# A change to a kernel

A Trainium2 kernel in Tile. Each change is traced through the code before it is run; then its result is given, and at the end why.

## The inputs

From the reference program:

~~~python
kernel_name = 'mk_flamingo_gated_d1_seqx_r2_88a314'
~~~

The reference program's inputs, by name, type and shape:

~~~text
x: float32 [4, 2048, 512]
ctx_1024: float32 [4, 128, 512]
g_xattn: float32 [1]
g_ffn: float32 [1]
L0_xattn_Wq: float32 [512, 512]
L0_xattn_bq: float32 [512]
L0_xattn_Wk: float32 [512, 512]
L0_xattn_bk: float32 [512]
L0_xattn_Wv: float32 [512, 512]
L0_xattn_bv: float32 [512]
L0_ffn_Wr: float32 [512, 8]
L0_ffn_br: float32 [8]
L0_ffn_W1: float32 [8, 512, 2048]
L0_ffn_b1: float32 [8, 2048]
L0_ffn_W2: float32 [8, 2048, 512]
L0_ffn_b2: float32 [8, 512]
~~~

## The kernel

This version passes the check below. Parts that the changes do not touch are left out, as marked.

~~~python
from contextlib import ExitStack
import numpy as np
import concourse.bacc as bacc
import concourse.bass as bass
import concourse.tile as tile
from concourse import mybir
from concourse.bass_utils import run_bass_kernel_spmd
from concourse.masks import make_identity
F32 = mybir.dt.float32
I32 = mybir.dt.int32
AF = mybir.ActivationFunctionType
ALU = mybir.AluOpType
AX = mybir.AxisListType
PSUM = bass.MemoryType.PSUM
DRAM = bass.MemoryType.DRAM
P = 128
EPS = 1e-5
BLOCKS = ((0, 0), (1, 0), (1, 1), (0, 1))
RIGHT = {1: 0, 2: 1, 3: 2, 7: 3, 4: 4, 5: 5, 6: 6}
FIRST, LAST = {1: 0, 2: 1, 7: 2, 6: 3}, {3: 0, 4: 1, 5: 2}
LEFT = {1: 0, 7: 1, 2: 2, 4: 3, 5: 4, 6: 5, 3: 6}
def layouts(i):
    x, cx = i["x"], i["ctx_1024"]
    B, N, H = x.shape
    KC, NB = H // P, N // (4 * P)
    W1, W2 = i["L0_ffn_W1"], i["L0_ffn_W2"]
    E, _, FF = W1.shape
    w1 = W1.reshape(E, 2, 2, P, 2, 2, 2, 2, P)
    w2 = W2.reshape(E, 2, 2, 2, 2, P, 2, 2 * P)
    w1 = np.stack(
        [
            np.stack([w1[:, j, v, :, :, l, m].transpose(0, 2, 3, 1, 4) for v, m in BLOCKS], 4)
            for j, l in BLOCKS
        ],
        4,
    )
    w2 = np.stack([w2[:, :, j, :, :, :, l].transpose(0, 1, 2, 4, 3, 5) for j, l in BLOCKS], 4)
    def inner(w):
        return w.reshape(KC, P, -1).transpose(1, 0, 2)
    def columns(v):
        return v.reshape(-1, P).T
    return {
        "x": x,
        "xT": x.reshape(B, NB, P, 4, KC, P).transpose(0, 1, 5, 4, 3, 2),
        "cxT": cx.reshape(B, -1, KC, P).transpose(3, 0, 2, 1),
        "g_x": i["g_xattn"],
        "g_f": i["g_ffn"],
        "WqT": inner(i["L0_xattn_Wq"].T),
        "Wk": inner(i["L0_xattn_Wk"]),
        "Wv": inner(i["L0_xattn_Wv"]),
        "bqk": np.concatenate([columns(i["L0_xattn_bq"]), columns(i["L0_xattn_bk"])], 1),
        "bv": i["L0_xattn_bv"],
        "Wr": inner(i["L0_ffn_Wr"]),
        "br": i["L0_ffn_br"],
        "W1": w1,
        "b1": i["L0_ffn_b1"].reshape(E, -1, P).transpose(0, 2, 1),
        "W2": w2,
        "b2": i["L0_ffn_b2"],
    }
def flamingo(tc, ctx, x, xT, cxT, g_x, g_f, WqT, Wk, Wv, bqk, bv, Wr, br, W1, b1, W2, b2, out):
    nc = tc.nc
    B, N, H = x.shape
    S = cxT.shape[3]
    E, FF = W1.shape[0], b1.shape[2] * P
    KC, FC = H // P, FF // P
    TB = 4 * P
    NBLK = N // TB
    NF = N // (2 * TB)
    Q = 2 * P
    assert S == P and H == 512 and FF == 2048
    def pool(name, bufs, stack=ctx, **kw):
        return stack.enter_context(tc.tile_pool(name=name, bufs=bufs, **kw))
    const = pool("const", 1)
    small = pool("small", 2)
    dram = pool("dram", 1, space=DRAM)
    def rows(t, b, blk):
        return t[b, blk * TB : (blk + 1) * TB, :].rearrange("(p s) h -> p s h", s=4)
    ident = const.tile([P, P], F32, name="ident")
    make_identity(nc, ident)
    mhalf = const.tile([P, 4], F32, name="mhalf")
    nc.gpsimd.memset(mhalf, -0.5)
    gx = const.tile([P, 1], F32, name="gx")
    gf = const.tile([P, 1], F32, name="gf")
    wr = const.tile([P, KC, E], F32, name="wr")
    brb = const.tile([P, E], F32, name="brb")
    cq = const.tile([P, B * S], F32, name="cq")
    bqk_t = const.tile([P, 2 * KC], F32, name="bqk_t")
# ... lines 88 to 96 left out
    iota_e = const.tile([P, E], F32, name="iota_e")
    ii = small.tile([P, E], I32, tag="iota", name="ii")
    nc.gpsimd.iota(ii, [[1, E]], base=0, channel_multiplier=0)
    nc.vector.tensor_copy(iota_e, ii)
    x1d, y1d, z2d, Md, Vd = {}, {}, {}, {}, {}
    W1d, W2d = {}, {}
    for b in range(B):
        Md[b] = dram.tile([P, KC, S], F32, name=f"Md_{b}")
        Vd[b] = dram.tile([P, H], F32, name=f"Vd_{b}")
        for blk in range(NBLK):
            x1d[b, blk] = dram.tile([P, 4, H], F32, name=f"x1d_{b}_{blk}")
            y1d[b, blk] = dram.tile([P, 4, H], F32, name=f"y1d_{b}_{blk}")
            z2d[b, blk] = dram.tile([P, KC, TB], F32, name=f"z2d_{b}_{blk}")
        for fh in range(2):
            first_half = b == 0 and fh == 0
            for lo, n in [(i, 1) for i in range(7)] if first_half else ((0, 2), (2, 2), (4, 2), (6, 1)):
                for ab, k in (("A", 4), ("B", 3)):
                    d = dram.tile([P, n, 2, k, P], F32, name=f"W1d_{b}{fh}{lo}{ab}")
                    for i in range(n):
                        W1d[b, fh, lo + i, ab] = (d, i)
            for p in range(3, 7):
                W2d[b, fh, p] = dram.tile([P, 4, Q], F32, name=f"W2d_{b}_{fh}_{p}")
    zsum = {}
    MV = {}
    def attention(b, blk, pools):
        xp, xTp, wk, ps_t, ps_a = pools
        def wait(n):
            for _ in range(n):
                yield
        Mb, Vb = MV[b]
        xt = xp.tile([P, 4, H], F32, tag="x", name=f"x_{b}_{blk}")
        nc.sync.dma_start(xt, rows(x, b, blk))
        yield
        xTt = xTp.tile([P, KC, TB], F32, tag="xT", name=f"xT_{b}_{blk}")
        nc.sync.dma_start(xTt, xT[b, blk].rearrange("p c t q -> p c (t q)"))
        yield from wait(5)
        def statistics():
            mv = small.tile([P, 4, 2], F32, tag="mv", name="mv", bufs=4)
            for t in range(4):
                st = small.tile([P, 6], F32, tag="st", name="st", bufs=4)
                nc.vector.bn_stats(st, xt[:, t, :])
                nc.vector.bn_aggr(mv[:, t, :], st)
                yield
            rstd = small.tile([P, 4], F32, tag="rstd", name="rstd", bufs=4)
            ve = small.tile([P, 4], F32, tag="ve", name="ve", bufs=4)
            nc.vector.tensor_scalar(ve, mv[:, :, 1], EPS, None, ALU.add)
            nc.gpsimd.tensor_tensor(rstd, ve, mhalf, ALU.pow)
            yield
            return mv, rstd
        _, rstd = yield from statistics()
        psc = ps_a.tile([P, 4, S], F32, tag="pa", name="psc")
        sc = wk.tile([P, 4, S], F32, tag="wk", name="sc")
# ... lines 149 to 163 left out
        nmax = small.tile([P, 4], F32, tag="nmax", name="nmax", bufs=4)
        ssum = small.tile([P, 4], F32, tag="ssum", name="ssum", bufs=4)
# ... lines 166 to 175 left out
        pp = ps_t.tile([P, TB], F32, tag="pt", name="pp")
# ... lines 177 to 179 left out
        pT = wk.tile([P, TB], F32, tag="wk", name="pT")
        nc.scalar.copy(pT, pp)
        coef = small.tile([P, 4], F32, tag="coef", name="coef", bufs=4)
        nc.vector.reciprocal(coef, ssum)
        nc.vector.tensor_scalar(coef, coef, gx, None, ALU.mult)
        yield
        pav = {}
        for t in range(5):
            if t < 4:
                ps, tag = ((ps_a, "pa"), (ps_t, "pt"))[t % 2]
                pav[t] = ps.tile([P, H], F32, tag=tag, name="pav")
                nc.tensor.matmul(
                    pav[t], lhsT=pT[:, t * P : (t + 1) * P], rhs=Vb, start=True, stop=True
                )
            if t == 3:
                nc.sync.dma_start(x1d[b, blk][:, 0:2, :], xt[:, 0:2, :])
            if t:
                nc.vector.scalar_tensor_tensor(
                    xt[:, t - 1, :], pav[t - 1], coef[:, t - 1 : t], xt[:, t - 1, :],
                    ALU.mult, ALU.add,
                )
            yield
        mv, rstd = yield from statistics()
        nc.sync.dma_start(x1d[b, blk][:, 2:4, :], xt[:, 2:4, :])
        yield from wait(2)
        shift = small.tile([P, 4], F32, tag="shift", name="shift", bufs=4)
        nc.vector.scalar_tensor_tensor(shift, mv[:, :, 0], -1.0, rstd, ALU.mult, ALU.mult)
        yield
        z = xt
        for t in range(4):
            nc.scalar.activation(
                z[:, t, :], xt[:, t, :], AF.Identity,
                bias=shift[:, t : t + 1], scale=rstd[:, t : t + 1],
            )
            yield
        yield
        if blk == 0:
            zsum[b] = small.tile([P, KC, NBLK], F32, tag="zsum", name=f"zsum_{b}", bufs=2)
        zT = xTp.tile([P, KC, TB], F32, tag="xT", name=f"zT_{b}_{blk}")
        pt = {}
        for kc in range(KC + 1):
            if kc < KC:
                ps, tag = ((ps_t, "pt"), (ps_a, "pa"))[kc % 2]
                pt[kc] = ps.tile([P, TB], F32, tag=tag, name="pt")
                for t in range(4):
                    nc.tensor.transpose(
                        pt[kc][:, t * P : (t + 1) * P], z[:, t, kc * P : (kc + 1) * P], ident
                    )
            if kc:
                nc.scalar.activation(
                    zT[:, kc - 1, :], pt[kc - 1], AF.Copy,
                    accum_out=zsum[b][:, kc - 1, blk : blk + 1],
                )
            yield
        yield
        nc.sync.dma_start(z2d[b, blk], zT)
        yield
    with ExitStack() as first:
        sp = pool("setup", 1, first)
        pools = (
            pool("x0", 4, first), pool("xT0", 5, first), pool("wk0", 6, first),
            pool("ps_t0", 3, first, space=PSUM), pool("ps_a0", 3, first, space=PSUM),
        )
        ps_k = pool("ps_k", 2, first, space=PSUM)
        M0 = sp.tile([P, KC, S], F32, name="M0")
        V0 = sp.tile([P, H], F32, name="V0")
        MV[0] = (M0, V0)
        ctxT0 = sp.tile([P, 1, KC, S], F32, name="ctxT0")
        ctxTr = sp.tile([P, B - 1, KC, S], F32, name="ctxTr")
        w = {name: sp.tile([P, KC, H], F32, name=f"w{name}") for name in ("k", "q", "v")}
        nc.sync.dma_start(ctxT0, cxT[:, 0:1])
        nc.sync.dma_start(w["k"], Wk)
        nc.sync.dma_start(w["q"], WqT)
        bvb = sp.tile([P, H], F32, name="bvb")
        with nc.allow_non_contiguous_dma(reason="bias"):
            nc.scalar.dma_start(bvb, bv.partition_broadcast(P))
        bqb = sp.tile([P, KC, P], F32, name="bqb")
        nc.vector.tensor_copy(bqb, bqk_t[:, 0:KC].unsqueeze(2).to_broadcast([P, KC, P]))
        streams = [attention(0, blk, pools) for blk in range(NBLK)]
# ... lines 259 to 261 left out
        for m in range(KC):
            st = small.tile([P, 6], F32, tag="st", name="st", bufs=4)
            mq = small.tile([P, 2], F32, tag="mq", name="mq", bufs=2)
# ... lines 265 to 269 left out
        def keys(cT, n, KT, M, pc_out):
            for m in range(KC):
                pk = ps_k.tile([P, n, S], F32, tag="pk", name="pk")
                for kc in range(KC):
                    nc.tensor.matmul(
                        pk, lhsT=w["k"][:, kc, m * P : (m + 1) * P], rhs=cT[:, :, kc, :],
                        start=kc == 0, stop=kc == KC - 1,
                    )
                nc.vector.tensor_scalar(
                    KT[:, m, :], pk.rearrange("p n s -> p (n s)"), bqk_t[:, KC + m : KC + m + 1],
                    None, ALU.add,
                )
            for kc in range(KC):
                pm = ps_k.tile([P, n, S], F32, tag="pk", name="pm")
                for m in range(KC):
                    nc.tensor.matmul(
                        pm, lhsT=w["q"][:, m, kc * P : (kc + 1) * P], rhs=KT[:, m, :],
                        start=m == 0, stop=m == KC - 1,
                    )
                nc.scalar.copy(M(kc), pm)
            pc = ps_k.tile([P, n * S], F32, tag="pk", name="pc")
            for m in range(KC):
                nc.tensor.matmul(
                    pc, lhsT=bqb[:, m, :], rhs=KT[:, m, :], start=m == 0, stop=m == KC - 1
                )
            nc.scalar.copy(pc_out, pc)
        def values(cT, V):
            pv = ps_k.tile([P, H], F32, tag="pk", name="pv")
            for kc in range(KC):
                nc.tensor.matmul(
                    pv, lhsT=cT[:, kc, :], rhs=w["v"][:, kc, :], start=kc == 0, stop=kc == KC - 1
                )
            nc.vector.tensor_tensor(V, pv, bvb, ALU.add)
        KT0 = sp.tile([P, KC, S], F32, name="KT0")
        keys(ctxT0, 1, KT0, lambda kc: M0[:, kc : kc + 1, :], cq[:, 0:S])
        values(ctxT0[:, 0], V0)
        live = list(streams)
        skew = 10
        step = 0
        while any(live):
            for i, g in enumerate(live):
                if g is not None and step >= skew * i and next(g, StopIteration) is StopIteration:
                    live[i] = None
            step += 1
        KTr = sp.tile([P, KC, (B - 1) * S], F32, name="KTr")
        Ms = sp.tile([P, B - 1, KC, S], F32, name="Ms")
        keys(ctxTr, B - 1, KTr, lambda kc: Ms[:, :, kc, :], cq[:, S : B * S])
        Vs = sp.tile([P, B - 1, H], F32, name="Vs")
        for b in range(1, B):
            values(ctxTr[:, b - 1], Vs[:, b - 1, :])
            nc.scalar.dma_start(Md[b], Ms[:, b - 1, :, :])
            nc.scalar.dma_start(Vd[b], Vs[:, b - 1, :])
    mvp = pool("mvp", 1)
    pools = (
        pool("xp", 1), pool("xTp", 1), pool("wk", 2),
        pool("ps_t", 1, space=PSUM), pool("ps_a", 1, space=PSUM),
    )
    ps_a = pools[4]
    ps_f = pool("ps_f", 6, space=PSUM)
    wp = pool("wp", 7)
    stp = pool("stp", 1)
    hp = pool("hp", 1)
    xrp = pool("xrp", 1)
    rp = pool("rp", 1)
    cp_ = pool("cp", 4)
    s7p = pool("s7p", 2)
    zp = pool("zp", 1)
    expert = {}
    def route(b):
        zm = small.tile([P, KC], F32, tag="zm", name="zm")
        nc.vector.tensor_reduce(zm, zsum[b], AX.X, ALU.add)
        nc.vector.tensor_scalar(zm, zm, 1.0 / N, None, ALU.mult)
        zb = pools[2].tile([P, KC, P], F32, tag="wk", name="zb")
        nc.vector.tensor_copy(zb, zm.unsqueeze(2).to_broadcast([P, KC, P]))
        yield
        pr = ps_a.tile([P, E], F32, tag="pa", name="pr")
        for kc in range(KC):
            nc.tensor.matmul(
                pr, lhsT=zb[:, kc, :], rhs=wr[:, kc, :], start=kc == 0, stop=kc == KC - 1
            )
        sc = small.tile([P, E], F32, tag="rsc", name="rsc")
        nc.vector.tensor_tensor(sc, pr, brb, ALU.add)
        top = small.tile([P, 1], F32, tag="top", name="top")
        nc.vector.tensor_reduce(top, sc, AX.X, ALU.max)
        key = small.tile([P, E], F32, tag="key", name="key")
        nc.vector.tensor_scalar(key, sc, top, float(E), ALU.is_lt, ALU.mult)
        nc.vector.tensor_tensor(key, key, iota_e, ALU.add)
        e = small.tile([P, 1], F32, tag="e", name="e")
        nc.vector.tensor_reduce(e, key, AX.X, ALU.min)
        ei = small.tile([P, 1], I32, tag="ei", name="ei")
        nc.vector.tensor_copy(ei, e)
        ev = nc.sync.value_load(ei[0:1, 0:1], min_val=0, max_val=E - 1)
        b1T = small.tile([P, FC], F32, tag="b1T", name="b1T", bufs=2)
        with nc.allow_non_contiguous_dma(reason="bias"):
            nc.sync.dma_start(b1T, b1[bass.ds(ev, 1)].rearrange("e p c -> p (e c)"))
        expert[b] = [ev, b1T, None]
        yield
    def bias2_load(b):
        b2g = small.tile([P, H], F32, tag="b2g", name="b2g", bufs=1)
        with nc.allow_non_contiguous_dma(reason="bias"):
            nc.sync.dma_start(b2g, b2[bass.ds(expert[b][0], 1), :].to_broadcast([P, H]))
        expert[b][2] = b2g
    def bias2(b):
        b2g = expert[b][2]
        nc.vector.tensor_scalar(b2g, b2g, gf, None, ALU.mult)
    def outer_sums(eng, base, tt, ops=(0, 1, 2, 3)):
        b11, b21, b22, b12 = (base[:, i] for i in range(4))
        t4, t1, t2 = (tt[:, i] for i in range(3))
        for i in ops:
            o, l, r = ((t1, b12, b11), (t2, b22, t1), (t4, b21, t2), (b12, b22, b12))[i]
            eng.tensor_tensor(o, l, r, ALU.subtract)
            yield
    def inner_sums(eng, b, fh, pc, src, lo, n, slot, kinds="AB"):
        new = stp.tile([P, 2, 4, P], F32, tag="new", name="new", bufs=2)
        b11, b21, b22, b12 = (src[:, lo : lo + n, i, :] for i in range(4))
        t3, t2, t4, t1 = (new[:, 0:n, i, :] for i in range(4))
        for o, l, r in ((t1, b12, b11), (t2, b22, t1), (t4, b21, t2), (t3, b22, b12)):
            eng.tensor_tensor(o, l, r, ALU.subtract)
            yield
        da, db = (W1d[b, fh, slot, ab][0] for ab in "AB")
        for d, at, t in (
            (da, 0, src[:, lo : lo + n, 0:2, :]), (da, 2, new[:, 0:n, 0:2, :]),
            (db, 0, src[:, lo : lo + n, 2:3, :]), (db, 1, new[:, 0:n, 2:4, :]),
        ):
            if (d is da and "A" in kinds) or (d is db and "B" in kinds):
                later(d[:, :, pc, at : at + t.shape[2], :], t)
    stores = []
    AGE = 3
    def later(dst, src):
        stores.append([AGE, dst, src])
    def flush():
        for _, dst, src in stores:
            nc.sync.dma_start(dst, src)
        stores.clear()
    def older():
        for x in stores:
            x[0] -= 1
        while stores and stores[0][0] < 0:
            _, dst, src = stores.pop(0)
            nc.sync.dma_start(dst, src)
    def settle(n):
        for _ in range(n):
            older()
            yield
    def w1_base(b, fh, pc, t):
        nc.sync.dma_start(
            t, W1[bass.ds(expert[b][0], 1), fh, pc].rearrange("e p o i c -> p (e o) i c")
        )
    def stage_w1(b, fh, eng):
        for pc in range(2):
            flush()
            base = stp.tile([P, 4, 4, P], F32, tag="base", name="base")
            tt = stp.tile([P, 3, 4, P], F32, tag="tt", name="tt")
            w1_base(b, fh, pc, base)
            yield from settle(6)
            for _ in outer_sums(eng, base, tt):
                yield from settle(1)
            for src, lo, n, slot in ((base, 0, 2, 0), (base, 2, 2, 2), (tt, 0, 2, 4), (tt, 2, 1, 6)):
                for _ in inner_sums(eng, b, fh, pc, src, lo, n, slot):
                    yield from settle(1)
            yield from settle(AGE + 1)
    def stage_w1_first(eng):
        base = [hp.tile([P, 4, 4, P], F32, tag=f"h{i}", name=f"base{i}") for i in (11, 12)]
        tt = [hp.tile([P, 3, 4, P], F32, tag=f"h{i}", name=f"tt{i}") for i in (21, 22)]
        for pc in range(2):
            w1_base(0, 0, pc, base[pc])
        def source(m, pc):
            i = RIGHT[m]
            return base[pc][:, i] if i < 4 else tt[pc][:, i - 4]
        def part(m, kind):
            t = ring_tile(kind)
            for pc in range(2):
                b11, b21, b22, b12 = (source(m, pc)[:, i, :] for i in range(4))
                if kind == "A":
                    t1 = hp.tile([P, 4, Q], F32, tag=f"s{pc + 1}", name="t1")[:, 0, 0:P]
                    eng.tensor_tensor(t1, b12, b11, ALU.subtract)
                    eng.tensor_tensor(t[:, pc, 3, :], b22, t1, ALU.subtract)
                    eng.tensor_tensor(t[:, pc, 2, :], b22, b12, ALU.subtract)
                    nc.scalar.copy(t[:, pc, 0:2, :], source(m, pc)[:, 0:2, :])
                else:
                    a = Wt[0, "A", ORDER.index(m)]
                    eng.tensor_tensor(t[:, pc, 2, :], b12, b11, ALU.subtract)
                    eng.tensor_tensor(t[:, pc, 1, :], b21, a[:, pc, 3, :], ALU.subtract)
                    nc.scalar.copy(t[:, pc, 0, :], b22)
            d, at = W1d[0, 0, RIGHT[m], kind]
            nc.sync.dma_start(d[:, at], t)
            Wt[0, kind, ORDER.index(m)] = t
            ring["issued"] += 1
        part(1, "A")
        part(2, "A")
        part(1, "B")
        for pc in range(2):
            for _ in outer_sums(eng, base[pc], tt[pc]):
                pass
        part(6, "A")
        part(2, "B")
        part(7, "A")
        part(6, "B")
        for m in (7, 5, 4, 3):
            i = RIGHT[m]
            for pc in range(2):
                src, lo = (base[pc], i) if i < 4 else (tt[pc], i - 4)
                for _ in inner_sums(eng, 0, 0, pc, src, lo, 1, i, "B" if m == 7 else "AB"):
                    pass
                flush()
    def stage_w2(b, fh, eng):
        for kp in range(2):
            flush()
            base = stp.tile([P, 4, 2 * Q], F32, tag="base", name="base2")
            tt = stp.tile([P, 3, 2 * Q], F32, tag="tt", name="tt2")
            nc.sync.dma_start(
                base, W2[bass.ds(expert[b][0], 1), fh, kp].rearrange("e p o k c -> p (e o) (k c)")
            )
            yield from settle(6)
            for _ in outer_sums(eng, base, tt):
                yield from settle(1)
            for p in range(3, 7):
                src = base[:, 3] if p == 3 else tt[:, p - 4]
                later(W2d[b, fh, p][:, 2 * kp : 2 * kp + 2, :].rearrange("p k c -> p (k c)"), src)
            yield from settle(AGE + 1)
        flush()
    def stage(b, eng):
        for fh in range(2):
            yield from stage_w1(b, fh, eng)
            flush()
            staged_upto[0] += 1
            yield from stage_w2(b, fh, eng)
            staged_upto[0] += 1
    ORDER = (1, 2, 6, 7, 5, 4, 3)
    ORDER2 = (1, 7, 6, 2, 5, 4, 3)
    NS = B * NF * 2
    NW = 7
    Wt, items, staged_upto = {}, [], [0]
    for st in range(NS):
        items += [(st, "A", 0)]
        for i in range(7):
            items += [(st, "A", i + 1)] * (i < 6) + [(st, "B", i)]
        items += [(st, "2", i) for i in range(14)]
    ring = {"issued": 0, "freed": 0}
    def ring_tile(kind):
        t = wp.tile([P, 4 * Q], F32, tag="w", name="w")
        if kind == "2":
            return t.rearrange("p (k c) -> p k c", k=4)
        k = 4 if kind == "A" else 3
        return t[:, 0 : 2 * k * P].rearrange("p (c k f) -> p c k f", c=2, k=k)
    def fetch(freed=0):
        ring["freed"] += freed
        while ring["issued"] < min(ring["freed"] + NW, len(items)):
            st, kind, i = items[ring["issued"]]
            b, fh = st // (2 * NF), st % 2
            if 4 * b + 2 * fh + (kind == "2") >= staged_upto[0]:
                return
            t = ring_tile(kind)
            if kind == "2":
                m = ORDER2[i % 7]
                if RIGHT[m] < 3:
                    nc.sync.dma_start(
                        t.rearrange("p (a k) c -> p a k c", a=2),
                        W2[bass.ds(expert[b][0], 1), fh, :, :, RIGHT[m]].rearrange(
                            "e a p k c -> p (e a) k c"
                        ),
                    )
                else:
                    nc.sync.dma_start(t, W2d[b, fh, RIGHT[m]])
            else:
                d, at = W1d[b, fh, RIGHT[ORDER[i]], kind]
                nc.sync.dma_start(t, d[:, at])
            Wt[st, kind, i] = t
            ring["issued"] += 1
    def chain(bank, left, right, ks, fresh):
        for c in range(2):
            for k in range(ks):
                nc.tensor.matmul(
                    bank[:, c, :], lhsT=left(k, c), rhs=right(k, c),
                    start=fresh and c == 0 and k == 0, stop=c == 1 and k == ks - 1,
                    skip_group_check=True,
                )
                yield
    def bank(name):
        return ps_f.tile([P, 2, Q], F32, tag="pf", name=name)
    def inner(product, copied, begun, summed, done):
        t = {}
        def m1():
            t["X"] = bank("X")
            product(t["X"], 1, True)
            t["Y"] = bank("Y")
            nc.scalar.copy(t["Y"], t["X"])
        def m7():
            t["Q"] = bank("Q")
            product(t["Q"], 7, True)
            t["s7"] = copied(t["Q"])
        def m6():
            product(t["Y"], 6, False)
            begun(t["Q"], t["Y"])
        def m2():
            product(t["X"], 2, False)
            done(11, t["X"])
        def m5():
            product(t["Y"], 5, False)
            summed(22, t["s7"][22], t["Y"])
        def m4():
            product(t["Q"], 4, False)
            summed(21, t["s7"][21], t["Q"])
        def m3():
            product(t["Y"], 3, False)
            done(12, t["Y"])
        return {1: m1, 2: m2, 3: m3, 4: m4, 5: m5, 6: m6, 7: m7}
    Zs = {}
    def z_prepare(b, blk):
        z = {}
        for m, i, j in ((1, 0, 0), (2, 0, 1), (7, 1, 0), (4, 1, 1)):
            z[m] = zp.tile([P, 7, Q], F32, tag=f"z{m}", name=f"z{m}")
            nc.sync.dma_start(
                z[m][:, 0:4, :],
                z2d[b, 2 * blk + i][:, 2 * j : 2 * j + 2, :].rearrange("p c (i q) -> p (c i) q", i=2),
            )
        for m in (5, 6, 3):
            z[m] = zp.tile([P, 7, Q], F32, tag=f"z{m}", name=f"z{m}")
        Zs[b, blk] = z
        for _ in range(9):
            yield
        def level2(m):
            a = [z[m][:, i, :] for i in range(7)]
            for o, l, r, op in (
                (4, 1, 3, ALU.add), (5, 4, 0, ALU.subtract),
                (1, 0, 1, ALU.subtract), (6, 2, 5, ALU.subtract),
            ):
                nc.gpsimd.tensor_tensor(a[o], a[l], a[r], op)
                yield
        def level1(o, l, r, op):
            nc.vector.tensor_tensor(z[o][:, 0:4, :], z[l][:, 0:4, :], z[r][:, 0:4, :], op)
        level1(5, 7, 4, ALU.add)
        yield
        level1(6, 5, 1, ALU.subtract)
        yield
        level1(7, 1, 7, ALU.subtract)
        yield
        level1(3, 2, 6, ALU.subtract)
        yield
        for m in (1, 2, 6, 7, 4, 5, 3):
            yield from level2(m)
    h = {}
    def hsum(to, a, b, op, cp):
        for k in (slice(0, 2), slice(2, 4)):
            x, y, z = (t[:, 0 if t.shape[1] == 1 else cp, k, :] for t in (to, a, b))
            nc.vector.tensor_tensor(x, y, z, op)
    def s3(cp):
        hsum(h[21], h[11], h[21], ALU.subtract, cp)
    def s2(cp):
        hsum(h["s2"], h[22], h[21], ALU.subtract, cp)
    def s1(cp):
        hsum(h["s1"], h["s2"], h[11], ALU.add, cp)
    def s4(cp):
        hsum(h[12], h[12], h["s2"], ALU.subtract, cp)
    def ffn1(b, blk, fh):
        s = (b * NF + blk) * 2 + fh
        b1T = expert[b][1]
        z = Zs[b, blk]
        for ij in (11, 12, 21, 22):
            h[ij] = hp.tile([P, 2, 4, Q], F32, tag=f"h{ij}", name=f"h{ij}")
        r, u = {}, {}
        waiting = []
        def relu(ij, j, src):
            v, m = divmod(j - 11, 10)
            f = fh * 8 + (ij % 10 - 1) * 4 + 2 * m
            for c in range(2):
                nc.scalar.activation(
                    h[ij][:, v, 2 * m + c, :], src[:, c, :], AF.Relu,
                    bias=b1T[:, f + c : f + c + 1],
                )
        def ctile():
            return cp_.tile([P, 2, Q], F32, tag="c", name="c")
        BASE = {2: (11, r), 4: (21, u), 3: (12, r)}
        def sums(m, j, v, eng):
# ... lines 644 to 650 left out
            elif m == 7:
                v_, m_ = divmod(j - 11, 10)
                if ("t", v_) not in u:
                    u["t", v_] = hp.tile([P, 2, 2, Q], F32, tag=f"s{2 - v_}", name="u")
# ... lines 655 to 661 left out
        def group(i):
            m = ORDER[i]
            wa, wb = Wt.pop((s, "A", i)), None
            def product(bk, q, fresh):
                nonlocal wb
                if q in LAST and wb is None:
                    wb = Wt.pop((s, "B", i))
                wt, at = (wa, FIRST[q]) if q in FIRST else (wb, LAST[q])
                for _ in chain(
                    bk, lambda k, c: wt[:, c, at, :], lambda k, c: z[m][:, LEFT[q], :], 1, fresh
                ):
                    pass
            def copied(v):
                t = s7p.tile([P, 2, Q], F32, tag="s7", name="s7")
                nc.scalar.copy(t, v)
                if m not in BASE:
                    return {21: t, 22: t}
                t22 = s7p.tile([P, 2, Q], F32, tag="s722", name="s722")
                nc.vector.tensor_tensor(t22, BASE[m][1][22], v, ALU.add)
                return {21: t, 22: t22}
            def begun(q, y):
                if m in BASE:
                    nc.vector.tensor_tensor(q, BASE[m][1][21], y, ALU.add)
                else:
                    nc.scalar.copy(q, y)
            def first(j):
                r[j] = rp.tile([P, 2, Q], F32, tag=f"r{j}", name=f"r{j}")
                return r[j]
            def summed(j, a, v):
                if m == 1:
                    nc.vector.tensor_tensor(first(j), a, v, ALU.add)
                elif m in BASE:
                    c = ctile()
                    nc.vector.tensor_tensor(c, a, v, ALU.add)
                    waiting.append((BASE[m][0], j, c))
                else:
                    c = cp_.tile([P, 2, Q], F32, tag="cg", name="cg", bufs=2)
                    nc.vector.tensor_tensor(c, a, v, ALU.add)
                    sums(m, j, c, nc.gpsimd)
            def done(j, v):
                if m == 1:
                    nc.scalar.copy(first(j), v)
                else:
                    sums(m, j, v, nc.vector)
# ... lines 706 to 724 left out
    def ffn2(b, blk, fh, half):
        s = (b * NF + blk) * 2 + fh
        b2g = expert[b][2]
        for si in ("s1", "s2"):
            h[si] = hp.tile([P, 1, 4, Q], F32, tag=si, name=si)
        A = {1: h[11], 2: h[12], 7: h[21], 5: h["s1"], 4: h[22], 6: h["s2"], 3: h[12]}
        xr, s7 = {}, {}
        def tokens(t, i, cp):
            return t[b, 2 * blk + i][:, 2 * cp : 2 * cp + 2, :]
        def load(cp):
            for i in (1, 0):
                xr[cp, i] = xrp.tile([P, 2, H], F32, tag=f"xr{i}", name="xr")
                nc.sync.dma_start(xr[cp, i], tokens(y1d if fh else x1d, i, cp))
        def bias(cp, i):
            if not fh:
                nc.vector.tensor_tensor(
                    xr[cp, i], xr[cp, i], b2g.unsqueeze(1).to_broadcast([P, 2, H]), ALU.add
                )
        def store(cp, i):
            if fh:
                nc.sync.dma_start(
                    rows(out, b, 2 * blk + i)[:, 2 * cp : 2 * cp + 2, :], xr[cp, i]
                )
            else:
                nc.sync.dma_start(tokens(y1d, i, cp), xr[cp, i])
        def add(cp, j, v):
            i, m = divmod(j - 11, 10)
            o = xr[cp, i][:, :, m * Q : (m + 1) * Q]
            nc.vector.scalar_tensor_tensor(o, v, gf, o, ALU.mult, ALU.add)
        def group(cp):
            def product(bk, q, fresh):
                wt = Wt.pop((s, "2", cp * 7 + ORDER2.index(q)))
                a = A[q][:, 0 if A[q].shape[1] == 1 else cp]
                for i, _ in enumerate(chain(
                    bk, lambda k, c: a[:, k, c * P : (c + 1) * P],
                    lambda k, c: wt[:, k, :], 4, fresh,
                )):
                    if i == 3:
                        half()
                fetch(1)
            def copied(v):
                t = s7p.tile([P, 2, Q], F32, tag="s7", name="s7")
                nc.scalar.copy(t, v)
                s7[cp] = t
                return {21: t, 22: t}
# ... lines 770 to 778 left out
        for cp in range(2):
# ... lines 780 to 810 left out
    def ahead(b):
        Mb = mvp.tile([P, KC, S], F32, tag="M", name=f"M_{b}")
        Vb = mvp.tile([P, H], F32, tag="V", name=f"V_{b}")
        nc.sync.dma_start(Mb, Md[b])
        nc.sync.dma_start(Vb, Vd[b])
        MV[b] = (Mb, Vb)
        for blk in range(NBLK):
            yield from attention(b, blk, pools)
        yield from route(b)
    for _ in range(6):
        bk = bank("begin")
        nc.tensor.matmul(
            bk.rearrange("p a q -> p (a q)"), lhsT=ident, rhs=cq, start=True, stop=True
        )
    def run(gen):
        for _ in gen:
            pass
    run(z_prepare(0, 0))
    run(route(0))
    stage_w1_first(nc.vector)
    bias2_load(0)
    staged_upto[0] += 1
    fetch()
    run(stage_w2(0, 0, nc.gpsimd))
    staged_upto[0] += 1
    def second_half():
        yield from stage_w1(0, 1, nc.gpsimd)
        flush()
        staged_upto[0] += 1
        yield from stage_w2(0, 1, nc.gpsimd)
        staged_upto[0] += 1
    def all_ahead():
        for b in range(1, B):
            yield from ahead(b)
            ready[0] = b
    ready = [0]
    slow, staged = all_ahead(), second_half()
    due = {"slow": 0.0, "staged": 0.0}
    PACE = {"slow": (0.75, 0.62, 0.62), "staged": (0.95, 1.05, 0.8, 0.7)}
    next_stage = 1
    def tick(dt, weight):
        nonlocal slow, staged, next_stage
        if staged is None and next_stage <= ready[0]:
            staged = stage(next_stage, nc.gpsimd)
            next_stage += 1
        due["staged"] += dt * PACE["staged"][next_stage - 1] if staged else 0.0
        while staged is not None and due["staged"] >= 1:
            due["staged"] -= 1
            if next(staged, StopIteration) is StopIteration:
                staged = None
        due["slow"] += dt * weight * PACE["slow"][min(ready[0], 2)] if slow else 0.0
        while slow is not None and due["slow"] >= 1:
            due["slow"] -= 1
            if next(slow, StopIteration) is StopIteration:
                slow = None
    for _ in range(50):
        next(slow)
    ctx.enter_context(tc.manual_schedule())
    for b in range(B):
        for blk in range(NF):
            for fh in range(2):
                while staged_upto[0] <= 4 * b + 2 * fh and staged is not None:
                    next(staged)
                fetch()
                for _ in ffn1(b, blk, fh):
                    tick(0.87, 0.75)
                if blk == 0 and fh == 0:
                    bias2(b)
                prep = iter(())
# ... lines 880 to 900 left out
def kernel(**inputs):
    nc = bacc.Bacc("TRN2", target_bir_lowering=False, num_devices=1)
    arrays, args = {}, []
    for name, a in layouts({k: np.asarray(v) for k, v in inputs.items()}).items():
        a = np.ascontiguousarray(a)
        arrays[f"in_{name}_dram"] = a
        args.append(
            nc.dram_tensor(
# ... lines 909 to 911 left out
    shape = inputs["x"].shape
    args.append(nc.dram_tensor("out_0_dram", shape, F32, kind="ExternalOutput").ap())
# ... lines 914 to 919 left out
~~~

## The check

Each version is built for the chip and then run in the instruction-level simulator with its race detector on. The run must end, and the outputs must be finite and agree with the reference within bounds. A version can fail by a data race, a semaphore race, a deadlock, NaN or inf, wrong values, a read of memory that it has not written, or a refusal by the build. The simulator fills memory that was never written with NaN and refuses most reads of bytes that still belong to an earlier tile. Tile gives a tile its slot at its first write; tiles of one tag take their slots in the order in which the code first writes them, while other ready work may be reordered; a deadlock over slots is found when the kernel is built.

## Change 1, to the kernel above

~~~diff
--- before.py
+++ after.py
@@ -16,8 +16,9 @@
 P = 128
 EPS = 1e-5
 BLOCKS = ((0, 0), (1, 0), (1, 1), (0, 1))
+INNER = ((0, 0), (1, 0), (0, 1), (1, 1))
 RIGHT = {1: 0, 2: 1, 3: 2, 7: 3, 4: 4, 5: 5, 6: 6}
-FIRST, LAST = {1: 0, 2: 1, 7: 2, 6: 3}, {3: 0, 4: 1, 5: 2}
+FIRST, LAST = {6: 0, 1: 1, 2: 2, 7: 3}, {3: 0, 4: 1, 5: 2}
 LEFT = {1: 0, 7: 1, 2: 2, 4: 3, 5: 4, 6: 5, 3: 6}
 def layouts(i):
     x, cx = i["x"], i["ctx_1024"]
@@ -29,7 +30,7 @@
     w2 = W2.reshape(E, 2, 2, 2, 2, P, 2, 2 * P)
     w1 = np.stack(
         [
-            np.stack([w1[:, j, v, :, :, l, m].transpose(0, 2, 3, 1, 4) for v, m in BLOCKS], 4)
+            np.stack([w1[:, j, v, :, :, l, m].transpose(0, 2, 3, 1, 4) for v, m in INNER], 4)
             for j, l in BLOCKS
         ],
         4,
@@ -108,28 +109,23 @@
             y1d[b, blk] = dram.tile([P, 4, H], F32, name=f"y1d_{b}_{blk}")
             z2d[b, blk] = dram.tile([P, KC, TB], F32, name=f"z2d_{b}_{blk}")
         for fh in range(2):
-            first_half = b == 0 and fh == 0
-            for lo, n in [(i, 1) for i in range(7)] if first_half else ((0, 2), (2, 2), (4, 2), (6, 1)):
-                for ab, k in (("A", 4), ("B", 3)):
-                    d = dram.tile([P, n, 2, k, P], F32, name=f"W1d_{b}{fh}{lo}{ab}")
-                    for i in range(n):
-                        W1d[b, fh, lo + i, ab] = (d, i)
-            for p in range(3, 7):
-                W2d[b, fh, p] = dram.tile([P, 4, Q], F32, name=f"W2d_{b}_{fh}_{p}")
+            for lo, n in ((0, 4), (4, 3)):
+                W1d[b, fh, lo] = dram.tile([P, n, 2, 7, P], F32, name=f"W1d_{b}{fh}{lo}")
+            W2d[b, fh] = dram.tile([P, 2, 4, 2, Q], F32, name=f"W2d_{b}{fh}")
     zsum = {}
     MV = {}
     def attention(b, blk, pools):
-        xp, xTp, wk, ps_t, ps_a = pools
+        xp, xTp, wk, ps_t, ps_a, queue = pools
         def wait(n):
             for _ in range(n):
                 yield
         Mb, Vb = MV[b]
         xt = xp.tile([P, 4, H], F32, tag="x", name=f"x_{b}_{blk}")
-        nc.sync.dma_start(xt, rows(x, b, blk))
-        yield
+        queue.dma_start(xt, rows(x, b, blk))
+        yield from wait(5)
         xTt = xTp.tile([P, KC, TB], F32, tag="xT", name=f"xT_{b}_{blk}")
         nc.sync.dma_start(xTt, xT[b, blk].rearrange("p c t q -> p c (t q)"))
-        yield from wait(5)
+        yield from wait(6)
         def statistics():
             mv = small.tile([P, 4, 2], F32, tag="mv", name="mv", bufs=4)
             for t in range(4):
@@ -191,8 +187,6 @@
                 nc.tensor.matmul(
                     pav[t], lhsT=pT[:, t * P : (t + 1) * P], rhs=Vb, start=True, stop=True
                 )
-            if t == 3:
-                nc.sync.dma_start(x1d[b, blk][:, 0:2, :], xt[:, 0:2, :])
             if t:
                 nc.vector.scalar_tensor_tensor(
                     xt[:, t - 1, :], pav[t - 1], coef[:, t - 1 : t], xt[:, t - 1, :],
@@ -200,10 +194,11 @@
                 )
             yield
         mv, rstd = yield from statistics()
-        nc.sync.dma_start(x1d[b, blk][:, 2:4, :], xt[:, 2:4, :])
-        yield from wait(2)
+        yield from wait(3)
         shift = small.tile([P, 4], F32, tag="shift", name="shift", bufs=4)
         nc.vector.scalar_tensor_tensor(shift, mv[:, :, 0], -1.0, rstd, ALU.mult, ALU.mult)
+        yield
+        queue.dma_start(x1d[b, blk], xt)
         yield
         z = xt
         for t in range(4):
@@ -212,7 +207,7 @@
                 bias=shift[:, t : t + 1], scale=rstd[:, t : t + 1],
             )
             yield
-        yield
+        yield from wait(2)
         if blk == 0:
             zsum[b] = small.tile([P, KC, NBLK], F32, tag="zsum", name=f"zsum_{b}", bufs=2)
         zT = xTp.tile([P, KC, TB], F32, tag="xT", name=f"zT_{b}_{blk}")
@@ -231,14 +226,21 @@
                     accum_out=zsum[b][:, kc - 1, blk : blk + 1],
                 )
             yield
-        yield
-        nc.sync.dma_start(z2d[b, blk], zT)
-        yield
+        queue.dma_start(z2d[b, blk], zT)
+        yield
+    def together(streams):
+        live = list(streams)
+        step = 0
+        while any(live):
+            for i, g in enumerate(live):
+                if g is not None and step >= 10 * i and next(g, StopIteration) is StopIteration:
+                    live[i] = None
+            step += 1
     with ExitStack() as first:
         sp = pool("setup", 1, first)
         pools = (
             pool("x0", 4, first), pool("xT0", 5, first), pool("wk0", 6, first),
-            pool("ps_t0", 3, first, space=PSUM), pool("ps_a0", 3, first, space=PSUM),
+            pool("ps_t0", 3, first, space=PSUM), pool("ps_a0", 3, first, space=PSUM), nc.sync,
         )
         ps_k = pool("ps_k", 2, first, space=PSUM)
         M0 = sp.tile([P, KC, S], F32, name="M0")
@@ -303,14 +305,7 @@
         KT0 = sp.tile([P, KC, S], F32, name="KT0")
         keys(ctxT0, 1, KT0, lambda kc: M0[:, kc : kc + 1, :], cq[:, 0:S])
         values(ctxT0[:, 0], V0)
-        live = list(streams)
-        skew = 10
-        step = 0
-        while any(live):
-            for i, g in enumerate(live):
-                if g is not None and step >= skew * i and next(g, StopIteration) is StopIteration:
-                    live[i] = None
-            step += 1
+        together(streams)
         KTr = sp.tile([P, KC, (B - 1) * S], F32, name="KTr")
         Ms = sp.tile([P, B - 1, KC, S], F32, name="Ms")
         keys(ctxTr, B - 1, KTr, lambda kc: Ms[:, :, kc, :], cq[:, S : B * S])
@@ -320,33 +315,26 @@
             nc.scalar.dma_start(Md[b], Ms[:, b - 1, :, :])
             nc.scalar.dma_start(Vd[b], Vs[:, b - 1, :])
     mvp = pool("mvp", 1)
-    pools = (
-        pool("xp", 1), pool("xTp", 1), pool("wk", 2),
-        pool("ps_t", 1, space=PSUM), pool("ps_a", 1, space=PSUM),
-    )
-    ps_a = pools[4]
-    ps_f = pool("ps_f", 6, space=PSUM)
-    wp = pool("wp", 7)
+    xp, xTp, wkp = pool("xp", 1), pool("xTp", 1), pool("wk", 2)
+    zp = pool("zp", 1)
     stp = pool("stp", 1)
     hp = pool("hp", 1)
-    xrp = pool("xrp", 1)
-    rp = pool("rp", 1)
-    cp_ = pool("cp", 4)
-    s7p = pool("s7p", 2)
-    zp = pool("zp", 1)
+    wp = pool("wp", 6)
     expert = {}
-    def route(b):
+    def route(b, ps):
         zm = small.tile([P, KC], F32, tag="zm", name="zm")
         nc.vector.tensor_reduce(zm, zsum[b], AX.X, ALU.add)
         nc.vector.tensor_scalar(zm, zm, 1.0 / N, None, ALU.mult)
-        zb = pools[2].tile([P, KC, P], F32, tag="wk", name="zb")
+        zb = wkp.tile([P, KC, P], F32, tag="wk", name="zb")
         nc.vector.tensor_copy(zb, zm.unsqueeze(2).to_broadcast([P, KC, P]))
         yield
-        pr = ps_a.tile([P, E], F32, tag="pa", name="pr")
+        yield
+        pr = ps.tile([P, E], F32, tag="pa", name="pr")
         for kc in range(KC):
             nc.tensor.matmul(
                 pr, lhsT=zb[:, kc, :], rhs=wr[:, kc, :], start=kc == 0, stop=kc == KC - 1
             )
+        yield
         sc = small.tile([P, E], F32, tag="rsc", name="rsc")
         nc.vector.tensor_tensor(sc, pr, brb, ALU.add)
         top = small.tile([P, 1], F32, tag="top", name="top")
@@ -358,8 +346,10 @@
         nc.vector.tensor_reduce(e, key, AX.X, ALU.min)
         ei = small.tile([P, 1], I32, tag="ei", name="ei")
         nc.vector.tensor_copy(ei, e)
+        yield
+        yield
         ev = nc.sync.value_load(ei[0:1, 0:1], min_val=0, max_val=E - 1)
-        b1T = small.tile([P, FC], F32, tag="b1T", name="b1T", bufs=2)
+        b1T = small.tile([P, FC], F32, tag="b1T", name="b1T", bufs=3)
         with nc.allow_non_contiguous_dma(reason="bias"):
             nc.sync.dma_start(b1T, b1[bass.ds(ev, 1)].rearrange("e p c -> p (e c)"))
         expert[b] = [ev, b1T, None]
@@ -372,27 +362,13 @@
     def bias2(b):
         b2g = expert[b][2]
         nc.vector.tensor_scalar(b2g, b2g, gf, None, ALU.mult)
-    def outer_sums(eng, base, tt, ops=(0, 1, 2, 3)):
-        b11, b21, b22, b12 = (base[:, i] for i in range(4))
-        t4, t1, t2 = (tt[:, i] for i in range(3))
-        for i in ops:
-            o, l, r = ((t1, b12, b11), (t2, b22, t1), (t4, b21, t2), (b12, b22, b12))[i]
+    def outer_sums(eng, b11, b21, b22, b12, t4, t1, t2):
+        for o, l, r in ((t1, b12, b11), (t2, b22, t1), (t4, b21, t2), (b12, b22, b12)):
             eng.tensor_tensor(o, l, r, ALU.subtract)
             yield
-    def inner_sums(eng, b, fh, pc, src, lo, n, slot, kinds="AB"):
-        new = stp.tile([P, 2, 4, P], F32, tag="new", name="new", bufs=2)
-        b11, b21, b22, b12 = (src[:, lo : lo + n, i, :] for i in range(4))
-        t3, t2, t4, t1 = (new[:, 0:n, i, :] for i in range(4))
-        for o, l, r in ((t1, b12, b11), (t2, b22, t1), (t4, b21, t2), (t3, b22, b12)):
-            eng.tensor_tensor(o, l, r, ALU.subtract)
-            yield
-        da, db = (W1d[b, fh, slot, ab][0] for ab in "AB")
-        for d, at, t in (
-            (da, 0, src[:, lo : lo + n, 0:2, :]), (da, 2, new[:, 0:n, 0:2, :]),
-            (db, 0, src[:, lo : lo + n, 2:3, :]), (db, 1, new[:, 0:n, 2:4, :]),
-        ):
-            if (d is da and "A" in kinds) or (d is db and "B" in kinds):
-                later(d[:, :, pc, at : at + t.shape[2], :], t)
+    def inner_sums(eng, src):
+        t2, b11, b21, b12, b22, t4, t1 = (src[:, :, i, :] for i in range(7))
+        yield from outer_sums(eng, b11, b21, b22, b12, t4, t1, t2)
     stores = []
     AGE = 3
     def later(dst, src):
@@ -411,81 +387,39 @@
         for _ in range(n):
             older()
             yield
-    def w1_base(b, fh, pc, t):
-        nc.sync.dma_start(
-            t, W1[bass.ds(expert[b][0], 1), fh, pc].rearrange("e p o i c -> p (e o) i c")
-        )
     def stage_w1(b, fh, eng):
         for pc in range(2):
             flush()
-            base = stp.tile([P, 4, 4, P], F32, tag="base", name="base")
-            tt = stp.tile([P, 3, 4, P], F32, tag="tt", name="tt")
-            w1_base(b, fh, pc, base)
+            base = stp.tile([P, 4, 7, P], F32, tag="base", name="base")
+            tt = stp.tile([P, 3, 7, P], F32, tag="tt", name="tt")
+            nc.sync.dma_start(
+                base[:, :, 1:5, :],
+                W1[bass.ds(expert[b][0], 1), fh, pc].rearrange("e p o i c -> p (e o) i c"),
+            )
             yield from settle(6)
-            for _ in outer_sums(eng, base, tt):
+            for _ in outer_sums(
+                eng, *(t[:, i, 1:5, :] for t, n in ((base, 4), (tt, 3)) for i in range(n))
+            ):
                 yield from settle(1)
-            for src, lo, n, slot in ((base, 0, 2, 0), (base, 2, 2, 2), (tt, 0, 2, 4), (tt, 2, 1, 6)):
-                for _ in inner_sums(eng, b, fh, pc, src, lo, n, slot):
+            for src, lo in ((base, 0), (tt, 4)):
+                for _ in inner_sums(eng, src):
                     yield from settle(1)
+                later(W1d[b, fh, lo][:, :, pc], src)
             yield from settle(AGE + 1)
-    def stage_w1_first(eng):
-        base = [hp.tile([P, 4, 4, P], F32, tag=f"h{i}", name=f"base{i}") for i in (11, 12)]
-        tt = [hp.tile([P, 3, 4, P], F32, tag=f"h{i}", name=f"tt{i}") for i in (21, 22)]
-        for pc in range(2):
-            w1_base(0, 0, pc, base[pc])
-        def source(m, pc):
-            i = RIGHT[m]
-            return base[pc][:, i] if i < 4 else tt[pc][:, i - 4]
-        def part(m, kind):
-            t = ring_tile(kind)
-            for pc in range(2):
-                b11, b21, b22, b12 = (source(m, pc)[:, i, :] for i in range(4))
-                if kind == "A":
-                    t1 = hp.tile([P, 4, Q], F32, tag=f"s{pc + 1}", name="t1")[:, 0, 0:P]
-                    eng.tensor_tensor(t1, b12, b11, ALU.subtract)
-                    eng.tensor_tensor(t[:, pc, 3, :], b22, t1, ALU.subtract)
-                    eng.tensor_tensor(t[:, pc, 2, :], b22, b12, ALU.subtract)
-                    nc.scalar.copy(t[:, pc, 0:2, :], source(m, pc)[:, 0:2, :])
-                else:
-                    a = Wt[0, "A", ORDER.index(m)]
-                    eng.tensor_tensor(t[:, pc, 2, :], b12, b11, ALU.subtract)
-                    eng.tensor_tensor(t[:, pc, 1, :], b21, a[:, pc, 3, :], ALU.subtract)
-                    nc.scalar.copy(t[:, pc, 0, :], b22)
-            d, at = W1d[0, 0, RIGHT[m], kind]
-            nc.sync.dma_start(d[:, at], t)
-            Wt[0, kind, ORDER.index(m)] = t
-            ring["issued"] += 1
-        part(1, "A")
-        part(2, "A")
-        part(1, "B")
-        for pc in range(2):
-            for _ in outer_sums(eng, base[pc], tt[pc]):
-                pass
-        part(6, "A")
-        part(2, "B")
-        part(7, "A")
-        part(6, "B")
-        for m in (7, 5, 4, 3):
-            i = RIGHT[m]
-            for pc in range(2):
-                src, lo = (base[pc], i) if i < 4 else (tt[pc], i - 4)
-                for _ in inner_sums(eng, 0, 0, pc, src, lo, 1, i, "B" if m == 7 else "AB"):
-                    pass
-                flush()
     def stage_w2(b, fh, eng):
         for kp in range(2):
             flush()
-            base = stp.tile([P, 4, 2 * Q], F32, tag="base", name="base2")
-            tt = stp.tile([P, 3, 2 * Q], F32, tag="tt", name="tt2")
+            t = stp.tile([P, 4, 7, P], F32, tag="base", name="base2").rearrange(
+                "p o i c -> p (o i c)"
+            ).rearrange("p (o c) -> p o c", o=7)
             nc.sync.dma_start(
-                base, W2[bass.ds(expert[b][0], 1), fh, kp].rearrange("e p o k c -> p (e o) (k c)")
+                t[:, 0:4, :],
+                W2[bass.ds(expert[b][0], 1), fh, kp].rearrange("e p o k c -> p (e o) (k c)"),
             )
             yield from settle(6)
-            for _ in outer_sums(eng, base, tt):
+            for _ in outer_sums(eng, *(t[:, i, :] for i in range(7))):
                 yield from settle(1)
-            for p in range(3, 7):
-                src = base[:, 3] if p == 3 else tt[:, p - 4]
-                later(W2d[b, fh, p][:, 2 * kp : 2 * kp + 2, :].rearrange("p k c -> p (k c)"), src)
+            later(W2d[b, fh][:, kp].rearrange("p o k c -> p o (k c)"), t[:, 3:7, :])
             yield from settle(AGE + 1)
         flush()
     def stage(b, eng):
@@ -498,7 +432,7 @@
     ORDER = (1, 2, 6, 7, 5, 4, 3)
     ORDER2 = (1, 7, 6, 2, 5, 4, 3)
     NS = B * NF * 2
-    NW = 7
+    NW = 6
     Wt, items, staged_upto = {}, [], [0]
     for st in range(NS):
         items += [(st, "A", 0)]
@@ -530,10 +464,13 @@
                         ),
                     )
                 else:
-                    nc.sync.dma_start(t, W2d[b, fh, RIGHT[m]])
+                    nc.sync.dma_start(
+                        t.rearrange("p (a k) c -> p a k c", a=2), W2d[b, fh][:, :, RIGHT[m] - 3]
+                    )
             else:
-                d, at = W1d[b, fh, RIGHT[ORDER[i]], kind]
-                nc.sync.dma_start(t, d[:, at])
+                lo = 0 if RIGHT[ORDER[i]] < 4 else 4
+                at = slice(0, 4) if kind == "A" else slice(4, 7)
+                nc.sync.dma_start(t, W1d[b, fh, lo][:, RIGHT[ORDER[i]] - lo, :, at, :])
             Wt[st, kind, i] = t
             ring["issued"] += 1
     def chain(bank, left, right, ks, fresh):
@@ -575,6 +512,9 @@
             done(12, t["Y"])
         return {1: m1, 2: m2, 3: m3, 4: m4, 5: m5, 6: m6, 7: m7}
     Zs = {}
+    def run(gen):
+        for _ in gen:
+            pass
     def z_prepare(b, blk):
         z = {}
         for m, i, j in ((1, 0, 0), (2, 0, 1), (7, 1, 0), (4, 1, 1)):
@@ -814,25 +754,37 @@
         nc.sync.dma_start(Mb, Md[b])
         nc.sync.dma_start(Vb, Vd[b])
         MV[b] = (Mb, Vb)
-        for blk in range(NBLK):
-            yield from attention(b, blk, pools)
-        yield from route(b)
-    for _ in range(6):
-        bk = bank("begin")
-        nc.tensor.matmul(
-            bk.rearrange("p a q -> p (a q)"), lhsT=ident, rhs=cq, start=True, stop=True
-        )
-    def run(gen):
-        for _ in gen:
-            pass
-    run(z_prepare(0, 0))
-    run(route(0))
-    stage_w1_first(nc.vector)
-    bias2_load(0)
-    staged_upto[0] += 1
-    fetch()
-    run(stage_w2(0, 0, nc.gpsimd))
-    staged_upto[0] += 1
+    ahead(1)
+    with ExitStack() as second:
+        ps_t, ps_a = pool("ps_t1", 3, second, space=PSUM), pool("ps_a1", 3, second, space=PSUM)
+        x1p, xT1p, wk1p = pool("x1", 2, second), pool("xT1", 2, second), pool("wk1", 3, second)
+        here, there = (xp, xTp, wkp, ps_t, ps_a, nc.sync), (x1p, xT1p, wk1p, ps_t, ps_a, nc.sync)
+        streams = [attention(1, blk, here if blk == 2 else there) for blk in range(NBLK)]
+        run(z_prepare(0, 0))
+        run(route(0, ps_a))
+        bias2_load(0)
+        run(stage_w1(0, 0, nc.gpsimd))
+        flush()
+        staged_upto[0] += 1
+        fetch()
+        run(stage_w2(0, 0, nc.gpsimd))
+        staged_upto[0] += 1
+        together(streams)
+    ps_t, ps_a = pool("ps_t", 1, space=PSUM), pool("ps_a", 1, space=PSUM)
+    pools = (xp, xTp, wkp, ps_t, ps_a, nc.scalar)
+    ps_f = pool("ps_f", 6, space=PSUM)
+    xrp = pool("xrp", 1)
+    rp = pool("rp", 1)
+    cp_ = pool("cp", 4)
+    s7p = pool("s7p", 2)
+    with ExitStack() as begin:
+        zero = pool("zero", 1, begin).tile([P, 4 * P], mybir.dt.bfloat16, name="zero")
+        nc.vector.memset(zero, 0.0)
+        for _ in range(6):
+            bk = bank("begin")
+            nc.tensor.matmul(
+                bk.rearrange("p a q -> p (a q)"), lhsT=zero[:, 0:P], rhs=zero, start=True, stop=True
+            )
     def second_half():
         yield from stage_w1(0, 1, nc.gpsimd)
         flush()
@@ -840,13 +792,19 @@
         yield from stage_w2(0, 1, nc.gpsimd)
         staged_upto[0] += 1
     def all_ahead():
-        for b in range(1, B):
-            yield from ahead(b)
+        yield from route(1, ps_a)
+        ready[0] = 1
+        for b in range(2, B):
+            ahead(b)
+            yield
+            for blk in range(NBLK):
+                yield from attention(b, blk, pools)
+            yield from route(b, ps_a)
             ready[0] = b
     ready = [0]
     slow, staged = all_ahead(), second_half()
     due = {"slow": 0.0, "staged": 0.0}
-    PACE = {"slow": (0.75, 0.62, 0.62), "staged": (0.95, 1.05, 0.8, 0.7)}
+    PACE = {"slow": (0.7, 0.7, 0.7), "staged": (0.7, 0.7, 0.5, 0.5)}
     next_stage = 1
     def tick(dt, weight):
         nonlocal slow, staged, next_stage
@@ -863,8 +821,6 @@
             due["slow"] -= 1
             if next(slow, StopIteration) is StopIteration:
                 slow = None
-    for _ in range(50):
-        next(slow)
     ctx.enter_context(tc.manual_schedule())
     for b in range(B):
         for blk in range(NF):
~~~

### Trace

**Step 1, the diff in order.**
- `INNER`, `FIRST`, `layouts`: inner W1 order becomes b11, b21, b12, b22.
- DRAM: `W1d[b, fh, lo]` is `[P, n, 2, 7, P]`, `W2d[b, fh]` is `[P, 2, 4, 2, Q]`.
- `attention`: sixth pool entry `queue`, longer waits, one whole x1d store, z2d store on `queue`.
- `together`: the skewed loop as a function.
- Pools: `wp` 7 to 6, several opened later; `route(b, ps)`, b1T bufs 3.
- `outer_sums`, `inner_sums`, `stage_w1`, `stage_w2`: sums in place in 7-slot tiles; `stage_w1_first` removed.
- `fetch`: new source slices; `NW = 6`.
- `ahead` loses its yields; a `second` block runs batch 1 on 6 PSUM banks, with 2 `x`, 2 `xT`, 3 `wk` slots of its own.
- `begin` uses a bf16 zero tile; `all_ahead`, `PACE` change; the 50 early steps go.

**Step 2, are the W1 blocks matched to the products?** `base[:, :, 1:5, :]` receives b11, b21, b12, b22 in slots 1 to 4. `inner_sums` names the slots `t2, b11, b21, b12, b22, t4, t1`. `outer_sums` runs t1 = b12-b11, t2 = b22-t1, t4 = b21-t2, and last b12 = b22-b12, so slot 3 becomes t3 after its old value was used. `FIRST` takes 6 from slot 0 (t2), 1 from 1, 2 from 2, 7 from 3 (t3). The B slice 4:7 gives `LAST` 3 = b22, 4 = t4, 5 = t1. The same quantities as before.

**Step 3, the outer level.** The arguments are base 0 to 3 (b11, b21, b22, b12) on slots 1:5, then tt 0 to 2 (t4, t1, t2). Each tt block's slots 1:5 are written before `inner_sums(eng, tt)` reads them, and slots 0, 5, 6 are written inside it. All seven are therefore written before `later(W1d[b, fh, lo][:, :, pc], src)`, shapes `[P,4,7,P]` and `[P,3,7,P]`. Base's inner overwrite of b12 follows all outer reads of base. `fetch` uses index `RIGHT - lo`: for m=7, 3-0; m=4, 0; m=6, 2. The slice `[P,2,k,P]` equals the ring view.

**Step 4, W2.** The tile has 4·7·128 = 3584 elements, seen as 7 by 512. The DMA fills rows 0 to 3; the sums write rows 4, 5, 6 and replace row 3. Stored rows 3:7 are t3, t4, t1, t2, and `RIGHT[m] - 3` maps 7, 4, 5, 6 to 0, 1, 2, 3. `[P,2,2,Q]` matches `t` split with a=2.

**Step 5, can a pending store hold the single `base` slot against its successor?** AGE is 3, so `settle(AGE + 1)` issues the store on its fourth call, and each trip opens with `flush()`. The reader is always in the code before the next first write.

**Step 6, attention's moved store.** `queue.dma_start(x1d[b, blk], xt)` stands after the residual sums and before the in-place z activations; Tile's access history orders the write after the read. On `nc.scalar` the DMA is HWDGE, which the Trainium skill's DMA page allows for plain copies issued from ACT. The zT store follows the activation for kc = 3.

**Step 7, does stream 3 deadlock the second block?** `cq` as a 512-column rhs gives B = 4; four blocks are taken as NBLK. Blocks 0, 1, 3 share two `x1` slots; x_3 is first written at step 30 and needs x_0 released, after stream 0's z transposes. A cycle needs one of stream 0's remaining tiles to follow, in its tag, a tile that depends on x_3.
- `xT`: xT_0 at 5, xT_1 at 15, xT_3 at 35, then zT_0. xT_3 is a DMA that needs no x_3, and takes xT_0's slot after the scores; zT_0 takes xT_1's.
- `pt`/`pa`: let pp stand at local step L. The z transposes come about L+22 to L+26; pp_3 comes at L+30. psc_3 may hold one of three `pa` slots, leaving two.
- `mv`, `st`, `rstd`: stream 3's first statistics run at 41 to 45; stream 0's second at about L+6 to L+12. The order is safe if L is at most about 33. The first statistics end at 15, so psc stands at 16, and the unseen score and softmax lines would need some 17 yields to break it. Those yields are left out, so this stays a possible but not shown fault.

**Step 8, PSUM.** The second block takes 3+3 banks of 8 and closes; then 1+1+6 = 8. The `begin` matmul is `[P,128]` by `[P,512]` into one 2 KiB fp32 bank, both operands bf16 in SBUF and written by the memset. Later chains begin with `fresh`, except the `X` continuation and the `Y` and `Q` continuations on engine-written data. The Trainium skill's PSUM page says a matmul without `first_mm` adds where the bit is set, and engine writes leave bits alone. All six banks receive a full-width matmul first, so every column's bit is set, and two-column-half chains set both halves again.

**Step 9, SBUF in bytes.** Second block: xp 8192, xTp 8192, wkp 4096, zp 50176, stp 25088, hp 40960, wp 24576, mvp 4096 = 165376; plus x1 16384, xT1 16384, wk1 6144 = 204288. The older main phase had, beside const and small, 203776. The rise is 512, plus 64 for b1T. Printed const and small come to roughly 7 KB, giving about 211.3 KB against about 208 KiB. That fits with under 2 KB, though unseen const lines are not counted. The final phase is 165376 + 36864 = 202240, plus 1024 for `zero`, below the older total.

**Step 10, ring and staging.** At the first `fetch`, `staged_upto` is 1, so six W1 items pass (A0, A1, B0, A2, B1, A3) after their stores. Six slots serve `NW = 6`; in ffn2 each product frees one before fetching. The ffn1 calls that free are left out. `second_half` now has 44+28 = 72 yields at 0.7, about 103 units, against 88 at 0.95, about 93. `route(1)` ends after a few slow steps and sets `ready[0] = 1`, so stage 1 can follow at once. For b=2, `ahead(2)` is called only after all batch-1 attention is in the code, so the `M` and `V` slots are free to be reused. Exact tick counts lie in omitted lines.

**Step 11, names.** `ahead(1)` is now a plain call and sets `MV[1]` before any stream's first `next`. `route` writes `expert[0]` before `bias2_load` and `stage_w1`. `run` is defined earlier.

**Step 12, weighing.** No certain fault stands. The riskiest new access is x_3's first write into x_0's slot; the z transposes at L+26, before pp_3 at L+30, close the PSUM side. The residual risks are the statistics tags, whose margin rests on unseen yields, and space. A pass is forecast.

Verdict before the run: it passes the check (chance of passing: 76 in 100).

### Result

The version passed the check.

## Why change 1 passed

A near version deadlocked:

~~~text
DeadlockException: Deadlock detected!
Tile b1T_6365 (needed by I-6366, InstDMACopy from kernel.py::354) is waiting for a slot of tag 'b1T' (without tag= or offset=, a tile's tag is its name) of pool 'small' (bufs=2); all of that tag's slots are held by b1T_1689, b1T_4109.
If the tiles on a line above must be live at the same time, raise bufs= for their tag or give some of them another tag.
  line 870, in kernel: with tile.TileContext(nc) as tc:
~~~

From that version to this one:

~~~diff
--- before.py
+++ after.py
@@ -350,5 +350,5 @@
         yield
         ev = nc.sync.value_load(ei[0:1, 0:1], min_val=0, max_val=E - 1)
-        b1T = small.tile([P, FC], F32, tag="b1T", name="b1T", bufs=2)
+        b1T = small.tile([P, FC], F32, tag="b1T", name="b1T", bufs=3)
         with nc.allow_non_contiguous_dma(reason="bias"):
             nc.sync.dma_start(b1T, b1[bass.ds(ev, 1)].rearrange("e p c -> p (e c)"))
~~~

`b1T` was likeliest to break. Change 1 moves batch 1's attention into the `second` block, so `all_ahead` begins with `route(1, ps_a)` and proceeds to batch 2. `route(3)` can therefore be written while batch 1's last `ffn1` call is still to come. That call reads `b1T = expert[b][1]` as the Relu bias, so batch 1's tile cannot yet be released, and batch 2's waits for its own `ffn1`.

Three tiles are then live. `b1T = small.tile([P, FC], F32, tag="b1T", name="b1T", bufs=3)` gives each a slot. With `bufs=2`, the only differing line, the build reports `b1T_6365` waiting for slots held by `b1T_1689` and `b1T_4109`; these are likely batches 3, 1 and 2, as the message does not name batches.

In the old kernel `all_ahead` still had batch 1's attentions to run before `route(1)`. Two slots sufficed, likely because `route(3)` came only after batch 1's last `ffn1`.

The deciding rule comes from the message: a tile waits until a slot of its tag is released. The releasing reads stand later in code, after `tc.manual_schedule()`. That a fourth tile never overlaps batch 0's is shown by the passing run; the tick counts pass through left-out lines.

On a chip. No chip run of this version is shown, and a pass in the simulator leaves that open.

The trace in hindsight. The forecast was right, but the deciding tag was never tested. Step 9 counts "64 for b1T" as space only, and step 10 notes that `route(1)` now ends early yet checks only the `M` and `V` slots for batch 2. Step 12 names x_3's slot as riskiest; the near version broke at `b1T`. Step 7's statistics margin and step 10's tick counts rested on left-out lines, and step 9's const total was an estimate; the pass settles these doubts for the build and the simulator.

To carry over. When a change lets a later batch's preparation run earlier, count for every tag how many batches' tiles are live at once, up to the last read in code order, and compare with `bufs`.
